# Rescheduling of the segment-softmax mask steps and the PE-side softmax work within the node loop

A Trainium2 kernel in raw Bass, reviewed for correctness before it was run.

## The reference

~~~python
import numpy as np
import jax
import jax.numpy as jnp
def _softmax(x, axis=-1):
    return jax.nn.softmax(x, axis=axis)
def _gelu(x):
    return jax.nn.gelu(x, approximate=True)
def _silu(x):
    return jax.nn.silu(x)
def _sigmoid(x):
    return jax.nn.sigmoid(x)
def _layernorm(x, axis=-1, eps=1e-05):
    m = jnp.mean(x, axis=axis, keepdims=True)
    v = jnp.var(x, axis=axis, keepdims=True)
    return (x - m) / jnp.sqrt(v + eps)
def _scatter_add(tgt, idx, src, axis=0):
    return tgt.at[idx].add(src)
def _segment_sum(src, seg, n):
    return jax.ops.segment_sum(src, seg, n)
kernel_name = 'mk_gnn_resnorm_d2_gnn_r64_eb349b'
def setup_inputs(seed: int=0):
    np.random.seed(seed)
    _w = jnp.asarray
    def _rec_inputs():
        import jax
        import jax.numpy as jnp
        _gk = jax.random.key(seed)
        x = -0.0003713 + 1 * jax.random.normal(jax.random.fold_in(_gk, 1), (50000, 256), jnp.float32)
        src = jax.random.randint(jax.random.fold_in(_gk, 2), (12500,), 0, 50000, jnp.int32)
        dst = jnp.minimum((50000 * jax.random.uniform(jax.random.fold_in(_gk, 3), (12500,)) ** 2.0).astype(jnp.int32), 49999)
        _o = jnp.argsort(dst, stable=True)
        src = src[_o]
        dst = dst[_o]
        edge_attr_64 = -8.4373e-05 + 1.00001 * jax.random.normal(jax.random.fold_in(_gk, 12), (12500, 64), jnp.float32)
        edge_weight = jax.random.uniform(jax.random.fold_in(_gk, 14), (12500,), jnp.float32, 0.0, 0.999998)
        node_type_100 = jax.random.randint(jax.random.fold_in(_gk, 15), (50000,), 0, 100, jnp.int32)
        return (x, src, dst, edge_attr_64, edge_weight, node_type_100)
    x, src, dst, edge_attr_64, edge_weight, node_type_100 = _rec_inputs()
    def _L0_gnn_setup():
        import jax, jax.numpy as jnp
        import numpy as np
        N = 50000
        M = 12500
        H = 8
        DK = 32
        DV = 32
        DE = 256
        INV_SQRT_DK = float(1.0 / np.sqrt(DK))
        key = jax.random.key(seed)
        k0, k1, k2, k3 = jax.random.split(key, 4)
        x = jax.random.normal(k0, (N, DE), dtype=jnp.float32)
        edge_index = jax.random.randint(k1, (2, M), 0, N, dtype=jnp.int64)
        qkv_out = (2 * DK + DV) * H
        W_qkv = jax.random.normal(k2, (qkv_out, DE), dtype=jnp.float32) / np.sqrt(DE).astype(np.float32)
        b_qkv = jnp.zeros((qkv_out,), dtype=jnp.float32)
        W_ff = jax.random.normal(k3, (DE, DV * H), dtype=jnp.float32) / np.sqrt(DV * H).astype(np.float32)
        b_ff = jnp.zeros((DE,), dtype=jnp.float32)
        return {'x': x, 'edge_index': edge_index, 'W_qkv': W_qkv, 'b_qkv': b_qkv, 'W_ff': W_ff, 'b_ff': b_ff}
    _L0_gnn_all = _L0_gnn_setup()
    _L0_gnn_in = {k: v for k, v in _L0_gnn_all.items() if k in ('W_qkv', 'b_qkv', 'W_ff', 'b_ff')}
    del _L0_gnn_all
    def _L1_gnn_setup():
        import jax, jax.numpy as jnp
        import numpy as np
        N = 50000
        E = 12500
        C = 256
        RBF = 64
        NUM_SPECIES = 100
        CUTOFF = 5.0
        key = jax.random.key(seed)
        ks = jax.random.split(key, 10)
        node_z = jax.random.randint(ks[0], (N,), 0, NUM_SPECIES)
        node_feats = jax.random.normal(ks[1], (N, C), dtype=jnp.float32)
        senders = jax.random.randint(ks[2], (E,), 0, N)
        receivers = jnp.sort(jax.random.randint(ks[3], (E,), 0, N))
        edge_weight = jax.random.uniform(ks[4], (E,), dtype=jnp.float32)
        edge_feats = jax.random.normal(ks[5], (E, RBF), dtype=jnp.float32)
        embed_table = jax.random.normal(ks[6], (NUM_SPECIES, C), dtype=jnp.float32)
        lim_dp = float(np.sqrt(6.0 / (RBF + C)))
        W_dist = jax.random.uniform(ks[7], (RBF, C), minval=-lim_dp, maxval=lim_dp, dtype=jnp.float32)
        b_dist = jnp.zeros((C,), dtype=jnp.float32)
        lim_cb = float(np.sqrt(6.0 / (2 * C + C)))
        W_comb = jax.random.uniform(ks[8], (2 * C, C), minval=-lim_cb, maxval=lim_cb, dtype=jnp.float32)
        b_comb = jnp.zeros((C,), dtype=jnp.float32)
        return {'node_z': node_z, 'node_feats': node_feats, 'senders': senders, 'receivers': receivers, 'edge_weight': edge_weight, 'edge_feats': edge_feats, 'embed_table': embed_table, 'W_dist': W_dist, 'b_dist': b_dist, 'W_comb': W_comb, 'b_comb': b_comb}
    _L1_gnn_all = _L1_gnn_setup()
    _L1_gnn_in = {k: v for k, v in _L1_gnn_all.items() if k in ('embed_table', 'W_dist', 'b_dist', 'W_comb', 'b_comb')}
    del _L1_gnn_all
    return {'x': x, 'src': src, 'dst': dst, 'edge_attr_64': edge_attr_64, 'edge_weight': edge_weight, 'node_type_100': node_type_100, 'L0_gnn_W_qkv': _L0_gnn_in['W_qkv'], 'L0_gnn_b_qkv': _L0_gnn_in['b_qkv'], 'L0_gnn_W_ff': _L0_gnn_in['W_ff'], 'L0_gnn_b_ff': _L0_gnn_in['b_ff'], 'L1_gnn_embed_table': _L1_gnn_in['embed_table'], 'L1_gnn_W_dist': _L1_gnn_in['W_dist'], 'L1_gnn_b_dist': _L1_gnn_in['b_dist'], 'L1_gnn_W_comb': _L1_gnn_in['W_comb'], 'L1_gnn_b_comb': _L1_gnn_in['b_comb']}
def reference(x, src, dst, edge_attr_64, edge_weight, node_type_100, L0_gnn_W_qkv, L0_gnn_b_qkv, L0_gnn_W_ff, L0_gnn_b_ff, L1_gnn_embed_table, L1_gnn_W_dist, L1_gnn_b_dist, L1_gnn_W_comb, L1_gnn_b_comb):
    import jax
    import jax.numpy as jnp
    def _L0_gnn_ref(x, edge_index, W_qkv, b_qkv, W_ff, b_ff):
        import jax, jax.numpy as jnp
        import numpy as np
        N = 50000
        M = 12500
        H = 8
        DK = 32
        DV = 32
        DE = 256
        INV_SQRT_DK = float(1.0 / np.sqrt(DK))
        senders, receivers = (edge_index[0], edge_index[1])
        qkv = x @ W_qkv.T + b_qkv
        Q = qkv[:, :DK * H].reshape(N, H, DK)
        K = qkv[:, DK * H:2 * DK * H].reshape(N, H, DK)
        V = qkv[:, 2 * DK * H:].reshape(N, H, DV)
        att = jnp.einsum('mhd,mhd->mh', Q[receivers], K[senders]) * INV_SQRT_DK
        seg_max = jax.ops.segment_max(att, receivers, num_segments=N)
        e = jnp.exp(att - jax.lax.stop_gradient(seg_max)[receivers])
        denom = jax.ops.segment_sum(e, receivers, num_segments=N)[receivers]
        attention = jnp.where(denom > 0, e / denom, jnp.zeros_like(e))
        out = jax.ops.segment_sum(attention[:, :, None] * V[senders], receivers, num_segments=N)
        return out.reshape(N, H * DV) @ W_ff.T + b_ff
    def _L1_gnn_ref(node_z, node_feats, senders, receivers, edge_weight, edge_feats, embed_table, W_dist, b_dist, W_comb, b_comb):
        import jax, jax.numpy as jnp
        import numpy as np
        N = 50000
        E = 12500
        C = 256
        RBF = 64
        NUM_SPECIES = 100
        CUTOFF = 5.0
        cut = 0.5 * (jnp.cos(edge_weight * jnp.pi / CUTOFF) + 1.0)
        cut = cut * (edge_weight < CUTOFF).astype(jnp.float32)
        W = (edge_feats @ W_dist + b_dist) * cut[:, None]
        x_j = embed_table[node_z][senders]
        msgs = x_j * W
        agg = jax.ops.segment_sum(msgs, receivers, num_segments=node_feats.shape[0])
        out = jnp.concatenate([node_feats, agg], axis=1) @ W_comb + b_comb
        return out
    edge_index = jnp.stack([src, dst])
    x = _layernorm(x + _L0_gnn_ref(x, edge_index, L0_gnn_W_qkv, L0_gnn_b_qkv, L0_gnn_W_ff, L0_gnn_b_ff), axis=-1)
    x = _layernorm(x + _L1_gnn_ref(node_type_100, x, src, dst, edge_weight, edge_attr_64, L1_gnn_embed_table, L1_gnn_W_dist, L1_gnn_b_dist, L1_gnn_W_comb, L1_gnn_b_comb), axis=-1)
    return x
_drawn_inputs = setup_inputs
def setup_inputs(seed=0):
    import zlib
    import numpy as np
    out = dict(_drawn_inputs(seed))
    spreads = {'L0_gnn_b_qkv': (0.0, 0.296),
     'L0_gnn_b_ff': (0.0, 0.1),
     'L1_gnn_b_dist': (0.0, 0.324),
     'L1_gnn_b_comb': (0.0, 0.1)}
    factors = {'edge_weight': 8.0}
    for name, (base, spread) in spreads.items():
        noise = np.random.default_rng([zlib.crc32(name.encode()), seed]).standard_normal(out[name].shape)
        drawn = base * np.exp(spread * noise) if base else spread * noise
        out[name] = jnp.asarray(drawn.astype(out[name].dtype))
    for name, factor in factors.items():
        out[name] = (out[name] * factor).astype(out[name].dtype)
    return out
~~~

## The kernel before

This version passed the check below.

Parts that the change does not touch are left out, as marked.

~~~python
from contextlib import ExitStack
import concourse.bass as bass
from concourse import mybir
import numpy as np
P = 128
ALU = mybir.AluOpType
ACT = mybir.ActivationFunctionType
AX = mybir.AxisListType
F32 = mybir.dt.float32
BF16 = mybir.dt.bfloat16
I32 = mybir.dt.int32
F32R = mybir.dt.float32r
EPS = 1e-5
FAR = 1.0e30
SKIP = float(1 << 20)
CUTOFF = 5.0
def after(eng, sem, count):
    if count > 0:
        eng.wait_ge(sem, count)
def build(nc, x, src, dst, attr, weight, ntype, w_qkv, b_qkv, w_ff, b_ff, table, w_dist, b_dist, w_comb, b_comb, out):
    N, D = x.shape
    E, RBF = attr.shape
    SPECIES = table.shape[0]
    DC = D // P
    HD = 32
    HPC = P // HD
    SCALE = float(1.0 / np.sqrt(HD))
    ROWS = 4
    STEP = P * ROWS
    SLOTS = 4
    G = -(-N // STEP)
    REST = N - (G - 1) * STEP
    REST_J = 3
    REST_P = REST // REST_J
    assert REST_P * REST_J == REST and REST_P % 16 == 0 and REST_P <= P and G % 2 == 0
    EB = 2 * P
    B = -(-E // EB)
    T = 2 * B
    FULL_T, REST_E = divmod(E, P)
    TL = 7
    NCH = T // TL
    CH = TL * P
    H8 = D // HD
    RC = NCH * H8
    assert NCH * TL == T and RC <= P
    CHUNKS = 10
    CHUNK = E // CHUNKS
    assert CHUNK * CHUNKS == E
    assert T == FULL_T + 1 and B % 2 == 1 and T <= P
    LEAD = 9
    AFTER = LEAD + B
    ctx = ExitStack()
    def sb(name, shape, dt=F32):
        return ctx.enter_context(nc.sbuf_tensor(name, shape, dt))
    def sem(name):
        return ctx.enter_context(nc.semaphore(name))
    def sems(name):
        return [sem(f"{name}{i}") for i in range(2)]
    ps = ctx.enter_context(nc.psum_tensor("ps", [P, 8, 512], F32))
# ... lines 60 to 79 left out
    w_raw = raw.enter_context(nc.sbuf_tensor("w_raw", [P, 3 * DC + DC, D], F32))
# ... lines 81 to 106 left out
    zT = whole.enter_context(nc.sbuf_tensor("zT", [P, 2, DC, ROWS * P], F32))
# ... lines 108 to 110 left out
    stat = sb("stat", [P, SLOTS, ROWS, 6])
    mv = sb("mv", [P, SLOTS, ROWS, 2])
    sd1 = sb("sd1", [P, SLOTS, ROWS])
    r1 = sb("r1", [P, SLOTS, ROWS])
    yn = sb("yn", [P, SLOTS, ROWS * D])
    row_sum = sb("row_sum", [P, SLOTS, ROWS])
    junk = sb("junk", [P, ROWS, D])
    ss = sb("ss", [P, SLOTS, ROWS])
    sd2 = sb("sd2", [P, SLOTS, ROWS])
    r2 = sb("r2", [P, SLOTS, ROWS])
    on = sb("on", [P, SLOTS, ROWS * D])
    flags = sb("flags", [RC, 3])
    row4 = sb("row4", [1, 3, RC])
    thr, far = (sb(n, [1, 4, RC]) for n in ("thr", "far"))
    lr = sb("lr", [1, 2, RC + 2])
    cr = sb("cr", [1, 2, RC])
    carry = sb("carry", [RC, 2, 2])
    dch = sb("dch", [RC, CH + 2], I32)
    dcf = sb("dcf", [RC, CH + 2])
    v2, xd2, abc = (sb(n, [P, 2, 2, EB]) for n in ("v2", "xd2", "abc"))
    sbc, tybc = (sb(n, [P, 2, EB]) for n in ("sbc", "tybc"))
    at = sb("at", [P, 2, 2, RBF])
    sorting = ExitStack()
    def so(name, shape, dt=F32):
        return sorting.enter_context(nc.sbuf_tensor(name, shape, dt))
    pairs_i = so("pairs_i", [T, 2, P], I32)
    pairs_gt = so("pairs_gt", [T, P])
    descents = so("descents", [T, 1])
    dst_chunk = so("dst_chunk", [P, CHUNK], I32)
    place, less, tied, early_tied = (so(n, [P, CHUNK]) for n in ("place", "less", "tied", "early_tied"))
    s_dst, s_src, edge_i, rank_i = (so(n, [P, T], I32) for n in ("s_dst", "s_src", "edge_i", "rank_i"))
    s_wgt, dst_f, edge_f, rank = (so(n, [P, T]) for n in ("s_wgt", "dst_f", "edge_f", "rank"))
    part = so("part", [P, 1])
    m_rank, m_src, m_dst = (so(n, [P, 1], I32) for n in ("m_rank", "m_src", "m_dst"))
    m_wgt = so("m_wgt", [P, 1])
    m_attr = so("m_attr", [P, RBF])
    sorting.close()
    softmax = ExitStack()
    def sx(name, shape, dt=F32):
        return softmax.enter_context(nc.sbuf_tensor(name, shape, dt))
    same_c, next_c, first_c, last_c, neg_a, neg_b = (sx(n, [RC, CH]) for n in ("same_c", "next_c", "first_c", "last_c", "neg_a", "neg_b"))
    run_c, seg_c, ex_c, a_c = (sx(n, [RC, CH]) for n in ("run_c", "seg_c", "ex_c", "a_c"))
    softmax.close()
    last_pass = ExitStack()
    def lp(name, shape, dt=F32):
        return last_pass.enter_context(nc.sbuf_tensor(name, shape, dt))
    atc = lp("atc", [P, 2, RBF + 1])
    atT = lp("atT", [RBF + 1, EB])
    hot = lp("hot", [P, EB], F32R)
    emb, msg = (lp(n, [P, 2, EB]) for n in ("emb", "msg"))
    ev, num, zeT = (lp(n, [P, 2, 2, EB]) for n in ("ev", "num", "zeT"))
    agg = lp("agg", [P, 3, 2, EB])
    est = lp("est", [P, 2, 6])
    emv = lp("emv", [P, 2, 2])
    esd1, er1, ess, esd2, er2 = (lp(n, [P, 2]) for n in ("esd1", "er1", "ess", "esd2", "er2"))
    t2 = lp("t2", [P, 2, D])
    ye, oe = (lp(n, [P, 2, 2, D]) for n in ("ye", "oe"))
    ejunk = lp("ejunk", [P, 2, D])
    last_pass.close()
    xs, xd = (sb(n, [P, 2, 2, D]) for n in ("xs", "xd"))
    xs_hi, xs_lo, xd_hi, xd_lo = (sb(n, [P, 2, EB], F32R) for n in ("xs_hi", "xs_lo", "xd_hi", "xd_lo"))
    ze_hi, ze_lo = (z_lo[:, 0, c, :].rearrange("p (c n) -> p c n", c=2) for c in range(DC))
    xdT, vT = (sb(n, [P, 2, 2, EB]) for n in ("xdT", "vT"))
    qr, kr = (sb(n, [P, 2, EB]) for n in ("qr", "kr"))
    prod = sb("prod", [P, 2 * D])
    rest = sb("rest", [P, 13 * D])
    s_w = sem("weights_landed")
    s_rows = sem("edge_rows_landed")
    s_pad = sem("pads_set")
    s_const = sem("constants_set")
    s_lane = sem("lane_ready")
    s_id = sem("ident_ready")
    s_wchain = sem("weight_arithmetic")
    s_cm = sem("column_mean_ready")
    s_wready = sem("mix_weights_ready")
    s_wtp = sem("weight_transposed")
    s_wtc = sem("weight_copied")
    s_ef = sem("edge_rows_float")
    s_ep = sem("edge_columns_transposed")
    s_ec = sem("edge_columns_copied")
    s_sin = sem("cosine_ready")
# ... lines 192 to 264 left out
    c_flt = sem("chunk_receivers_float")
    c_mask = sem("chunk_masks_ready")
    c_neg = sem("chunk_offsets_ready")
    c_same = sem("same_receiver_stored")
    c_att = sem("chunk_scores_transposed")
    c_step = sem("chunk_steps_done")
    STEPS = ("flag0", "flag1", "flags", "running_maximum", "chunk_maximum", "flag_rows", "link0", "link1", "link2", "links", "far_links",
# ... lines 272 to 313 left out
    src_o = nc.dram_tensor("src_o", [E], I32).ap()
    dst_o = nc.dram_tensor("dst_o", [E], I32).ap()
    weight_o = nc.dram_tensor("weight_o", [E], F32).ap()
    attr_o = nc.dram_tensor("attr_o", [E, RBF], F32).ap()
    type_rows = nc.dram_tensor("type_rows", [T * P], F32).ap()
    xd_o = nc.dram_tensor("xd_o", [B, P, 2 * EB], F32).ap()
    v_o = nc.dram_tensor("v_o", [B, P, 2 * EB], F32).ap()
    a_o = nc.dram_tensor("a_o", [H8, T * P], F32).ap()
    same_o = nc.dram_tensor("same_o", [T * P], F32).ap()
# ... lines 323 to 335 left out
    def relaxed(g):
        return g < LEAD or g >= AFTER
    def split(g):
        return 3 if not relaxed(g + 1) else 2 if g < AFTER + B // 2 else 1
    def within(b):
        return 0 <= b < B
    def in_parts(g):
        return within(g - LEAD)
    def lows(g):
        return DC * min(max(g - LEAD, 0), B)
    def flat(a):
        return a.rearrange("p c n -> p (c n)")
    def own(eng, passed):
        eng.sem_inc(passed, 1)
    A, AB, C = 5, slice(5, 7), 7
    @block.sync
    def _(sp):
# ... lines 353 to 405 left out
        def chunk_load(t):
            if t == 0:
                sp.wait_ge(c_pad, 2)
                sp.dma_start(dch[0:H8, 1:CH + 2], row(dst_o, 0, CH + 1).to_broadcast([H8, CH + 1])).then_inc(c_dst, 16)
            elif t < NCH - 1:
                sp.dma_start(dch[H8 * t:H8 * (t + 1), :], row(dst_o, CH * t - 1, CH * (t + 1) + 1).to_broadcast([H8, CH + 2])).then_inc(c_dst, 16)
            else:
                n = E - (NCH - 1) * CH + 1
                sp.dma_start(dch[RC - H8:RC, 0:n], row(dst_o, E - n, E).to_broadcast([H8, n])).then_inc(c_dst, 16)
        def keep_values(b):
            par = b % 2
# ... lines 417 to 422 left out
        def same_store(t):
            sp.wait_ge(c_mask, 1)
            sp.dma_start(row(same_o, CH * t, CH * (t + 1)), same_c[H8 * t:H8 * t + 1, :]).then_inc(c_same, 16)
        type_blocks = type_rows.rearrange("(b n) -> b n", n=EB)
        def type_load(n):
# ... lines 428 to 458 left out
        for g in range(G):
# ... lines 460 to 466 left out
            if g == 5:
                attributes()
            b = g - LEAD
            if within(b - 1):
                keep_values(b - 1)
# ... lines 472 to 522 left out
    def _(pool):
# ... lines 524 to 532 left out
        pool.memset(ones_r[:].bitcast(F32), 1.0).then_inc(s_const, 1)
        pool.memset(dch[:, 0:CH + 1], -7).then_inc(c_pad, 1)
        pool.memset(dch[:, CH + 1:CH + 2], -9).then_inc(c_pad, 1)
        pool.wait_ge(s_const, 5)
        def move(t, e0):
# ... lines 538 to 545 left out
            for to, a in ((src_o.rearrange("(n a) -> n a", a=1), m_src), (dst_o.rearrange("(n a) -> n a", a=1), m_dst),
                          (weight_o.rearrange("(n a) -> n a", a=1), m_wgt), (attr_o, m_attr)):
                pool.indirect_dma_start(to, bass.IndirectOffsetOnAxis(m_rank[:], 0), a[:], None,
                                        bounds_check=E - 1, oob_is_err=False).then_inc(q_out, 16)
            pool.wait_ge(q_out, 64 * (t + 1))
# ... lines 551 to 595 left out
        def type_gather(t):
            pool.indirect_dma_start(ty[:, t, :], None, ntype_rows, bass.IndirectOffsetOnAxis(src_i[:, t:t + 1], 0)).then_inc(n_ty, 16)
        def receivers(n):
            par = n % 2
            after(pool, e_xdp, n - 1)
            for t in range(2):
                pool.indirect_dma_start(xd[:, par, t, :], None, x, bass.IndirectOffsetOnAxis(idx[:, n, 2 + t:3 + t], 0)).then_inc(e_g[par], 16)
        def senders(n):
            par = n % 2
            after(pool, e_xsp, n - 1)
            for t in range(2):
                pool.indirect_dma_start(xs[:, par, t, :], None, x, bass.IndirectOffsetOnAxis(idx[:, n, t:t + 1], 0)).then_inc(e_g[par], 16)
        def weigh(n):
            par = n % 2
# ... lines 610 to 618 left out
        def scatter(n):
            par = n % 2
            pool.wait_ge(e_oe, 2 * (n + 1))
            for t in range(2):
                pool.indirect_dma_start(out, bass.IndirectOffsetOnAxis(idx[:, n, 4 + t:5 + t], 0), oe[:, par, t, :], None,
                                        bounds_check=N - 1, oob_is_err=False).then_inc(e_sc[par], 16)
        z_add(2)
        for g in range(G):
            if inside(g + 3):
                z_add(g + 3)
            b = g - LEAD
            if within(b) and within(b + 2):
                receivers(b + 2)
# ... lines 632 to 638 left out
            if inside(g - 2) and relaxed(g - 1):
                final(g - 2)
            if g == LEAD - 4:
                pool.wait_ge(s_idx, 1)
            if g == LEAD - 4 or g == LEAD - 2:
                receivers((g + 4 - LEAD) // 2)
            if g == LEAD - 3 or g == LEAD - 1:
                senders((g + 3 - LEAD) // 2)
            if g == AFTER + 1:
                pool.wait_ge(c_mask, 1)
                pool.tensor_scalar(neg_a[:], same_c[:], FAR, -FAR, ALU.mult, ALU.add).then_inc(c_neg, 1)
            if g == AFTER + 2:
                pool.wait_ge(c_mask, 2)
                pool.tensor_scalar(neg_b[:], next_c[:], FAR, -FAR, ALU.mult, ALU.add).then_inc(c_neg, 1)
            if g == AFTER + 5:
                pool.wait_ge(c_mask, 3)
                pool.wait_ge(c_step, step["running_maximum"])
                pool.tensor_scalar(neg_a[:], first_c[:], FAR, -FAR, ALU.mult, ALU.add).then_inc(c_neg, 1)
            if g == AFTER + 6:
                pool.wait_ge(c_mask, 4)
                pool.wait_ge(c_step, step["chunk_maximum"])
                pool.tensor_scalar(neg_b[:], last_c[:], FAR, -FAR, ALU.mult, ALU.add).then_inc(c_neg, 1)
            if g == AFTER + 26:
                pool.wait_ge(n_ty, 16 * T)
# ... lines 663 to 681 left out
    def _(pe):
# ... lines 683 to 760 left out
        def v_product(b):
# ... lines 762 to 768 left out
            last.then_inc(e_vp, 1)
        def score_chunks():
            pe.wait_ge(e_att, B)
            pe.wait_ge(e_prod, B)
            pe.wait_ge(e_v, 2 * B)
            for g in range(TL):
                last = pe.transpose(ps[0:RC, A + g // 4, (g % 4) * P:(g % 4 + 1) * P], att[:, g * RC:(g + 1) * RC], ident[:])
            last.then_inc(c_att, 1)
        def chunk_ends(n):
            pe.wait_ge(c_step, step[("flags", "flag_rows", "chunk_sum")[n]])
            if n == 0:
                pe.wait_ge(e_q, B)
            else:
                pe.wait_ge(c_step, step[("", "chunk_maximum", "maximum_columns")[n]])
            of = [flags[:, k:k + 1] for k in range(3)] if n == 0 else [seg_c[:, CH - 1:CH], seg_c[:, 0:1]]
            for k, col in enumerate(of):
                last = mm(ps[0:1, C, k * P:k * P + RC], col, ident[0:RC, 0:RC], start=True, stop=True)
            last.then_inc(c_edge, 1)
        def carry_columns(n):
            pe.wait_ge(c_step, step["sum_carries" if n else "maximum_carries"])
            for k in range(2):
                last = mm(ps[0:RC, C, 3 * P + k:3 * P + k + 1], cr[0:1, k, :], one_col[0:1, :], start=True, stop=True)
            last.then_inc(c_colp, 1)
        def type_transposes():
            pe.wait_ge(n_tf, 1)
            pe.wait_ge(c_step, step["difference"])
            pe.transpose(ps[0:T, A, 0:P], tyf[:], ident[:]).then_inc(s_tyt, 1)
        FF, ZP, MIX, AGG, AT, EMB, WD = (0, 1), 2, 3, 4, 5, 6, 7
# ... lines 797 to 825 left out
                    hi, lo = (a[:, k, t * P:(t + 1) * P] for a in (ze_hi, ze_lo))
                    mm(bank(MIX)[:, t, :], hi, mix_hi[:, k, :], start=k == 0, stop=False)
                    mm(bank(MIX)[:, t, :], hi, mix_lo[:, k, :], start=False, stop=False)
                    last = mm(bank(MIX)[:, t, :], lo, mix_hi[:, k, :], start=False, stop=k == DC - 1)
            last.then_inc(e_mixp, 1)
        def aggregate(n):
            pe.wait_ge(e_agg, 2 * (n + 1))
            after(pe, e_t2, n)
            rows_product(bank(AGG), agg[:, n % 3], wc[:, DC:2 * DC, :], True).then_inc(e_aggp, 1)
        def attribute_columns(n):
            pe.wait_ge(e_atc, 3 * (n + 1))
            after(pe, e_atT, n)
            for t in range(2):
                last = pe.transpose(ps[0:RBF + 1, AT, t * P:(t + 1) * P], atc[:, t, :], ident[:])
            last.then_inc(e_atp, 1)
        def embedding(n):
            pe.wait_ge(e_hot, n + 1)
            after(pe, e_emb, n)
            for c in range(2):
                for k in range(2):
                    last = mm(bank(EMB)[:, c, :], tab2[:, k, c * P:(c + 1) * P], hot[0:SPECIES, :], start=k == 0, stop=k == 1)
            last.then_inc(e_embp, 1)
        def filters(n):
            pe.wait_ge(e_atT, n + 1)
            after(pe, e_msg, n)
            for c in range(2):
                last = mm(bank(WD)[:, c, :], wd[:, c * P:(c + 1) * P], atT[:], start=True, stop=True)
            last.then_inc(e_wdp, 1)
        x_transposes(0)
        pe.wait_ge(s_const, 2)
        pe.wait_ge(s_wchain, 7)
        for k in range(DC):
            last = mm(ps[:, 3, 0:D], ones_mean[:], wc[:, k, :], start=k == 0, stop=k == DC - 1)
        last.then_inc(s_cm, 1)
        pe.wait_ge(s_hs, 5)
        pe.wait_ge(o_desc, 1)
        mm(ps[0:1, C, 0:1], descents[:], one_col[0:T, :], start=True, stop=True).then_inc(o_sum, 1)
        pe.wait_ge(s_wready, 2)
        for g in range(G):
            b = g - LEAD
            if g == AFTER + 1:
                score_chunks()
            if g == AFTER + 4:
                chunk_ends(0)
            if g == AFTER + 7:
                chunk_ends(1)
            if g == AFTER + 9:
                carry_columns(0)
            if g == AFTER + 16:
                chunk_ends(2)
            if g == AFTER + 18:
                carry_columns(1)
            if g == AFTER + 33:
                type_transposes()
            if b == 0:
                pe.wait_ge(s_wtc, 6)
                pe.wait_ge(s_wlo, 4)
                pe.wait_ge(s_brow, 2)
            if within(b):
                columns(b)
            z_product(g, 0)
            if inside(g + 1):
                x_transposes(g + 1)
            if g == 3:
                edge_columns()
            if g == 6 or g == 7:
                weight_transposes(g - 6)
            if within(b):
                q_product(b)
                k_product(b)
                v_product(b)
            z_product(g, 1)
        pe.wait_ge(c_out, 16)
        pe.wait_ge(c_same, 16 * NCH)
        pe.wait_ge(s_tyc, 1)
        pe.wait_ge(s_tab, 2)
        pe.wait_ge(s_brow, 2)
        for i in range(-1, B + 2):
            if within(i + 1):
                attribute_columns(i + 1)
            if i == 1:
                pe.wait_ge(n_tc, 2 * G)
                pe.wait_ge(n_yy, 2 * G)
            if within(i - 1):
                ff(i - 1)
            if within(i - 2):
                z_rows(i - 2)
                aggregate(i - 2)
            if within(i + 1):
                embedding(i + 1)
            if within(i - 2):
                mix(i - 2)
            if within(i + 1):
                filters(i + 1)
    @block.scalar
    def _(act):
        def zT_copy(g):
            for c in range(DC):
                act.wait_ge(n_tp, 2 * g + c + 1)
                after(act, n_y, 2 * (g - 1))
                to = z_hi if in_parts(g) else zT
                act.activation(to[:, g % 2, c, :], ps[:, c, :], ACT.Identity, bias=bff_col[:, c:c + 1]).then_inc(n_tc, 1)
        def std1(g):
            q = g % SLOTS
            np_, nj = size(g)
            act.wait_ge(n_mv, g + 1)
            after(act, n_r1, g - SLOTS + 1)
            act.activation(sd1[0:np_, q, 0:nj], mv[0:np_, q, 0:nj, 1], ACT.Sqrt, bias=eps_col[0:np_, :]).then_inc(n_s1, 1)
        def squares(g, h):
            q = g % SLOTS
            np_, nj = size(g)
            after(act, n_s2, g)
            act.wait_ge(n_yy, 2 * g + h + 1)
            for j in range(2 * h, min(2 * h + 2, nj)):
                last = act.activation(junk[0:np_, j, :], yn[0:np_, q, j * D:(j + 1) * D], ACT.Square,
                                      scale=float(D ** -0.5), accum_out=ss[0:np_, q, j:j + 1])
            last.then_inc(n_ss, 1)
        def std2(g):
# ... lines 944 to 1016 left out
        def edge_squares(n):
# ... lines 1018 to 1020 left out
            for t in range(2):
                last = act.activation(ejunk[:, t, :], ye[:, par, t, :], ACT.Square, scale=float(D ** -0.5), accum_out=ess[:, t:t + 1])
            last.then_inc(e_ss, 1)
            act.wait_ge(e_ss, n + 1)
# ... lines 1025 to 1037 left out
        for g in range(G):
            b = g - LEAD
            if inside(g + 1):
                std1(g + 1)
# ... lines 1042 to 1099 left out
    def _(dve):
# ... lines 1101 to 1113 left out
        dve.wait_ge(s_wsum, 2)
        dve.tensor_scalar(wc_mean[:], wc_mean[:], 1.0 / D, None, ALU.mult).then_inc(s_wsum, 1)
        dve.tensor_scalar(bc_mean[:], bc_mean[:], 1.0 / D, None, ALU.mult).then_inc(s_wsum, 1)
        dve.wait_ge(s_wsum, 4)
        for c in range(2 * DC):
            dve.tensor_scalar(wc[:, c, :], wc[:, c, :], wc_mean[:, c:c + 1], None, ALU.subtract).then_inc(s_wchain, 1)
        dve.tensor_scalar(bc[:], bc[:], bc_mean[:], None, ALU.subtract).then_inc(s_wchain, 1)
        dve.wait_ge(s_wchain, 7)
        dve.wait_ge(s_cm, 1)
# ... lines 1123 to 1131 left out
        def compare(c, t):
            n = 5 * (c * T + t)
            d, e, r = (a[:, bass.ds(t, 1)] for a in (dst_f, edge_f, rank))
            dve.tensor_scalar(less[:], dst_chunk[:], d, None, ALU.is_lt).then_inc(q_step, 1)
            dve.tensor_scalar(tied[:], dst_chunk[:], d, None, ALU.is_equal).then_inc(q_step, 1)
            dve.wait_ge(q_step, n + 2)
            own(dve, s_dve_passed)
# ... lines 1139 to 1150 left out
        with dve.If(dve.value_load(unsorted[0:1, 0:1], min_val=0, max_val=E) > 1):
# ... lines 1152 to 1158 left out
            with dve.Fori(0, CHUNKS) as c:
                dve.wait_ge(q_chunk, 16 * (c + 1))
                own(dve, s_dve_passed)
                with dve.Fori(0, T) as t:
                    compare(c, t)
                dve.tensor_scalar(edge_f[:], edge_f[:], -float(CHUNK), None, ALU.add).then_inc(q_shift, 1)
                dve.wait_ge(q_shift, c + 1)
                own(dve, s_dve_passed)
# ... lines 1167 to 1173 left out
        def edge_cutoffs():
# ... lines 1175 to 1178 left out
            dve.wait_ge(s_echain, 1)
            dve.tensor_scalar(ct_i[:], ct[:, 0, :], 0.5 / CUTOFF, None, ALU.mult).then_inc(s_echain, 1)
            dve.wait_ge(s_echain, 2)
            dve.tensor_copy(ct[:, 1, :], ct_i[:]).then_inc(s_echain, 1)
# ... lines 1183 to 1190 left out
        def edge_indices():
            dve.wait_ge(s_sin, 1)
            dve.tensor_scalar(ct[:, 0, :], ct[:, 3, :], 0.5, 0.5, ALU.mult, ALU.add).then_inc(s_echain, 1)
            dve.tensor_tensor(ct[:, 1, :], cols[:, 1, :], cols[:, 2, :], ALU.is_equal).then_inc(s_echain, 1)
            dve.wait_ge(s_echain, 9)
            dve.scalar_tensor_tensor(out=cut[:], in0=pairs(cols[:, 3, :]), scalar=CUTOFF, in1=pairs(ct[:, 0, :]), op0=ALU.is_lt, op1=ALU.mult).then_inc(s_echain, 1)
            dve.scalar_tensor_tensor(out=idx[:, :, 4:6], in0=pairs(ct[:, 1, :]), scalar=SKIP, in1=pairs(cols[:, 1, :]), op0=ALU.mult, op1=ALU.add).then_inc(s_echain, 1)
            dve.tensor_scalar(src_i[:], cols[:, 0, :], 0.0, None, ALU.max).then_inc(s_echain, 1)
            for k in range(2):
                dve.tensor_scalar(idx[:, :, 2 * k:2 * k + 2], pairs(cols[:, k, :]), 0.0, None, ALU.max).then_inc(s_echain, 1)
            dve.wait_ge(s_echain, 14)
            dve.wait_ge(s_lane, 1)
# ... lines 1203 to 1243 left out
        def final(g):
# ... lines 1245 to 1248 left out
            for j in range(split(g), nj):
                last = dve.tensor_scalar(on[0:np_, q, j * D:(j + 1) * D], yn[0:np_, q, j * D:(j + 1) * D],
                                         r2[0:np_, q, j:j + 1], None, ALU.mult, ALU.add, accum_out=row_sum[0:np_, q, j:j + 1])
            last.then_inc(n_od, 1)
        def receiver_low(n):
# ... lines 1254 to 1271 left out
            dve.tensor_tensor(prod[:], ps[:, A, :], flat(qr), ALU.mult).then_inc(e_prod, 1)
            dve.wait_ge(e_prod, b + 1)
            heads = prod[:].rearrange("p (t h f) -> p t h f", t=2, f=HD)
            r, g = divmod(2 * b, TL)
            if g + 1 < TL:
                dve.tensor_reduce(by_chunk[:, r, g:g + 2, :], heads, AX.X, ALU.add).then_inc(e_att, 1)
            else:
                dve.tensor_reduce(by_chunk[:, r, g, :], heads[:, 0], AX.X, ALU.add)
                dve.tensor_reduce(by_chunk[:, r + 1, 0, :], heads[:, 1], AX.X, ALU.add).then_inc(e_att, 1)
        def weight_low(k):
            dve.wait_ge(s_wtc, 3 * (k + 1))
            dve.tensor_tensor(w_lo[:, k, 0:2 * D], ps[:, A, :], w_hi[:, k, 0:2 * D], ALU.subtract).then_inc(s_wlo, 1)
            dve.tensor_tensor(w_lo[:, k, 2 * D:3 * D], ps[:, A + 1, 0:D], w_hi[:, k, 2 * D:3 * D], ALU.subtract).then_inc(s_wlo, 1)
        def bias_parts():
            dve.wait_ge(s_blow, 2)
            dve.tensor_tensor(b_rows[HD:HD + 1], b_raw[HD:HD + 1], b_hi[HD:HD + 1], ALU.subtract).then_inc(s_brow, 1)
        def table_parts():
            dve.wait_ge(s_w, 16 * 7)
            dve.tensor_copy(tab2[:, 0, :], tab[:]).then_inc(s_tab, 1)
            dve.wait_ge(s_tab, 1)
            dve.tensor_tensor(tab2[:, 1, :], tab[:], tab2[:, 0, :], ALU.subtract).then_inc(s_tab, 1)
        scores_c = ps[0:RC, AB, :].rearrange("p a n -> p (a n)")[:, 0:CH]
        def in_rows(n, k):
            dve.wait_ge(c_edge, n + 1)
            src = ps[0:1, C, 0:k * P].rearrange("p (k n) -> p k n", n=P)[:, :, 0:RC].rearrange("p k (t h) -> p k h t", h=H8)
            for j in range(k):
                last = dve.tensor_copy(row4[0:1, j, :].rearrange("p (h t) -> p h t", h=H8), src[:, j])
            last.then_inc(c_step, 1)
            dve.wait_ge(c_step, step[("flag_rows", "maximum_rows", "sum_rows")[n]])
        def carries(n, link, first, op):
            dve.tensor_tensor_scan(out=lr[0:1, 0, 1:RC + 1], data0=link[0:1, 2, :], data1=row4[0:1, 0, :], initial=first, op0=op[0], op1=op[1]).then_inc(c_step, 1)
            dve.tensor_tensor_scan(out=lr[0:1, 1, 1:RC + 1][:, ::-1], data0=link[0:1, 3, ::-1], data1=row4[0:1, 1, ::-1], initial=first, op0=op[0], op1=op[1]).then_inc(c_step, 1)
            dve.wait_ge(c_step, step["sum_scans" if n else "maximum_scans"])
            for k in range(2):
                dve.tensor_tensor(cr[0:1, k, :].rearrange("p (t h) -> p h t", h=H8), lr[0:1, k, 2 * k:2 * k + RC].rearrange("p (h t) -> p h t", h=H8),
                                  link[0:1, k, :].rearrange("p (h t) -> p h t", h=H8), op[0]).then_inc(c_step, 1)
        def carry_in(n):
            dve.wait_ge(c_colp, n + 1)
            dve.tensor_copy(carry[:, n, :], ps[0:RC, C, 3 * P:3 * P + 2]).then_inc(c_step, 1)
            dve.wait_ge(c_step, step["sum_columns" if n else "maximum_columns"])
        def softmax_step(k):
            if k == -2:
                dve.wait_ge(c_dst, 16 * NCH)
                dve.tensor_copy(dcf[:], dch[:]).then_inc(c_flt, 1)
            elif k == 0:
                dve.wait_ge(c_flt, 1)
                dve.tensor_tensor(same_c[:], dcf[:, 1:CH + 1], dcf[:, 0:CH], ALU.is_equal).then_inc(c_mask, 1)
            elif k == 1:
                dve.tensor_tensor(next_c[:], dcf[:, 1:CH + 1], dcf[:, 2:CH + 2], ALU.is_equal).then_inc(c_mask, 1)
            elif k == 2:
                dve.tensor_scalar(first_c[:], dcf[:, 1:CH + 1], dcf[:, 1:2], None, ALU.is_equal).then_inc(c_mask, 1)
                dve.wait_ge(c_mask, 3)
                dve.tensor_copy(flags[:, 0:1], same_c[:, 0:1]).then_inc(c_step, 1)
                dve.tensor_copy(flags[:, 1:2], first_c[:, CH - 1:CH]).then_inc(c_step, 1)
                dve.tensor_copy(flags[:, 2:3], next_c[:, CH - 1:CH]).then_inc(c_step, 1)
            elif k == 3:
                dve.tensor_scalar(last_c[:], dcf[:, 1:CH + 1], dcf[:, CH:CH + 1], None, ALU.is_equal).then_inc(c_mask, 1)
            elif k == 4:
                dve.wait_ge(c_neg, 1)
                dve.wait_ge(c_att, 1)
                dve.tensor_tensor_scan(out=run_c[:], data0=neg_a[:], data1=scores_c, initial=-FAR, op0=ALU.add, op1=ALU.max).then_inc(c_step, 1)
            elif k == 5:
                dve.wait_ge(c_neg, 2)
                dve.wait_ge(c_step, step["running_maximum"])
                dve.tensor_tensor_scan(out=seg_c[:, ::-1], data0=neg_b[:, ::-1], data1=run_c[:, ::-1], initial=-FAR, op0=ALU.add, op1=ALU.max).then_inc(c_step, 1)
            elif k == 6:
                in_rows(0, 3)
                dve.tensor_copy(thr[0:1, 0, :], row4[0:1, 0, :]).then_inc(c_step, 1)
                dve.tensor_copy(thr[0:1, 1, :], row4[0:1, 2, :]).then_inc(c_step, 1)
                dve.tensor_tensor(thr[0:1, 2, :], row4[0:1, 0, :], row4[0:1, 1, :], ALU.mult).then_inc(c_step, 1)
                dve.tensor_tensor(thr[0:1, 3, :], row4[0:1, 2, :], row4[0:1, 1, :], ALU.mult).then_inc(c_step, 1)
            elif k == 7:
                dve.wait_ge(c_step, step["links"])
                dve.tensor_scalar(far[:], thr[:], FAR, -FAR, ALU.mult, ALU.add).then_inc(c_step, 1)
            elif k == 8:
                dve.wait_ge(c_step, step["far_links"])
                in_rows(1, 2)
                carries(0, far, -FAR, (ALU.add, ALU.max))
            elif k == 10:
                carry_in(0)
                dve.wait_ge(c_neg, 3)
                dve.scalar_tensor_tensor(out=run_c[:], in0=neg_a[:], scalar=carry[:, 0, 0:1], in1=seg_c[:], op0=ALU.add, op1=ALU.max).then_inc(c_step, 1)
            elif k == 11:
                dve.wait_ge(c_neg, 4)
                dve.wait_ge(c_step, step["maximum0"])
                dve.scalar_tensor_tensor(out=a_c[:], in0=neg_b[:], scalar=carry[:, 0, 1:2], in1=run_c[:], op0=ALU.add, op1=ALU.max).then_inc(c_step, 1)
            elif k == 12:
                dve.wait_ge(c_step, step["maximum"])
                dve.tensor_tensor(run_c[:], scores_c, a_c[:], ALU.subtract).then_inc(c_step, 1)
            elif k == 14:
                dve.wait_ge(c_ex, 1)
                dve.tensor_tensor_scan(out=run_c[:], data0=same_c[:], data1=ex_c[:], initial=0.0, op0=ALU.mult, op1=ALU.add).then_inc(c_step, 1)
            elif k == 15:
                dve.wait_ge(c_step, step["running_sum"])
                dve.tensor_tensor_scan(out=seg_c[:, ::-1], data0=next_c[:, ::-1], data1=run_c[:, ::-1], initial=0.0, op0=ALU.mult, op1=ALU.max).then_inc(c_step, 1)
            elif k == 17:
                in_rows(2, 2)
                carries(1, thr, 0.0, (ALU.mult, ALU.add))
            elif k == 19:
                carry_in(1)
                dve.scalar_tensor_tensor(out=run_c[:], in0=first_c[:], scalar=carry[:, 1, 0:1], in1=seg_c[:], op0=ALU.mult, op1=ALU.add).then_inc(c_step, 1)
            elif k == 20:
                dve.wait_ge(c_step, step["sum0"])
                dve.scalar_tensor_tensor(out=a_c[:], in0=last_c[:], scalar=carry[:, 1, 1:2], in1=run_c[:], op0=ALU.mult, op1=ALU.add).then_inc(c_step, 1)
            elif 21 <= k < 25:
                lo, hi = (k - 21) * (CH // 4), (k - 20) * (CH // 4)
                dve.wait_ge(c_step, step["sum"])
                last = dve.reciprocal(run_c[:, lo:hi], a_c[:, lo:hi])
# ... lines 1380 to 1415 left out
        def onehot(n):
            par = n % 2
            dve.wait_ge(e_tb[par], 16 * (n // 2 + 1))
            after(dve, e_embp, n)
            dve.tensor_scalar(hot[0:SPECIES, :], tybc[0:SPECIES, par, :], lane[0:SPECIES, 0:1], None, ALU.is_equal).then_inc(e_hot, 1)
        def edge_stats(n):
            dve.wait_ge(e_zp, n + 1)
# ... lines 1423 to 1450 left out
        for g in range(G):
            b = g - LEAD
            if inside(g - 1):
                y(g - 1, 1)
            if inside(g - 2) and relaxed(g - 1):
                rstd2(g - 2)
            if inside(g + 2):
                stats(g + 2)
            if within(b):
                receiver_low(b)
            y(g, 0)
            if within(b):
                source_low(b)
            if inside(g + 2):
                moments(g + 2)
            if inside(g + 1):
                rstd1(g + 1)
            if inside(g - 1) and not relaxed(g):
                rstd2(g - 1)
            if in_parts(g + 1):
                z_low(g + 1)
            if within(b):
                scores(b)
            if inside(g - 1) and not relaxed(g):
                if relaxed(g - 1):
                    dve.wait_ge(n_od, g - 1)
                final(g - 1)
            if g == 2:
                edge_floats()
            if g == 3:
                edge_cutoffs()
            if g == 5:
                edge_indices()
            if g == 6 or g == 7:
                weight_low(g - 6)
            if g == 7:
                bias_parts()
            if g == 4:
                dve.wait_ge(s_mix, 2)
                for k in range(DC):
                    dve.tensor_tensor(mix_lo[:, k, :], w_mix[:, k, :], mix_hi[:, k, :], ALU.subtract).then_inc(s_mix, 1)
            if g == LEAD + 30:
                table_parts()
            softmax_step(g - AFTER)
        rstd2(G - 2)
        y(G - 1, 1)
        rstd2(G - 1)
        dve.wait_ge(c_out, 16)
        dve.wait_ge(c_same, 16 * NCH)
        for i in range(-2, B + 3):
            if within(i):
                sums(i)
                messages(i)
            if within(i - 3):
                edge_rstd2(i - 3)
            if within(i - 1):
                edge_z(i - 1)
            if within(i + 2):
                onehot(i + 2)
            if within(i - 2):
                edge_stats(i - 2)
                edge_y(i - 2)
    ctx.close()
_INS = ["x", "src", "dst", "edge_attr_64", "edge_weight", "node_type_100", "L0_gnn_W_qkv", "L0_gnn_b_qkv", "L0_gnn_W_ff",
        "L0_gnn_b_ff", "L1_gnn_embed_table", "L1_gnn_W_dist", "L1_gnn_b_dist", "L1_gnn_W_comb", "L1_gnn_b_comb"]
def kernel(**inputs):
    import numpy as _np
    import concourse.bacc as _bacc
    from concourse import mybir as _mybir
    from concourse.bass_utils import run_bass_kernel_spmd as _run
    nc = _bacc.Bacc("TRN2", target_bir_lowering=False, num_devices=1)
    arrays, args = {}, []
    for name in _INS:
        a = _np.ascontiguousarray(inputs[name])
        arrays[f"in_{name}_dram"] = a
        args.append(nc.dram_tensor(f"in_{name}_dram", a.shape, _mybir.dt.from_np(a.dtype), kind="ExternalInput").ap())
    out = nc.dram_tensor("out_dram", inputs["x"].shape, _mybir.dt.float32, kind="ExternalOutput").ap()
    build(nc, *args, out)
    r = _run(nc, [arrays], core_ids=[0])
    return r.results[0]["out_dram"]
~~~

## The change

The four receiver masks and the float conversion of the receiver chunks move from the trips around `AFTER` into spaced trips of the edge phase, through the table `MASKS`. The two mask `tensor_scalar` instructions gain an accumulator output, which keeps VectorE out of the 2-port mode that would block GpSimd. On TensorE the softmax transposes and carry products move behind `z_product(g, 1)`, so a wait for them no longer delays the node products of the same trip.

~~~diff
--- before.py
+++ after.py
@@ -147,8 +147,9 @@
     sorting.close()
     softmax = ExitStack()
     def sx(name, shape, dt=F32):
         return softmax.enter_context(nc.sbuf_tensor(name, shape, dt))
+    mask_sum = sx("mask_sum", [RC, 2])
     same_c, next_c, first_c, last_c, neg_a, neg_b = (sx(n, [RC, CH]) for n in ("same_c", "next_c", "first_c", "last_c", "neg_a", "neg_b"))
     run_c, seg_c, ex_c, a_c = (sx(n, [RC, CH]) for n in ("run_c", "seg_c", "ex_c", "a_c"))
     softmax.close()
     last_pass = ExitStack()
@@ -862,22 +863,8 @@
         mm(ps[0:1, C, 0:1], descents[:], one_col[0:T, :], start=True, stop=True).then_inc(o_sum, 1)
         pe.wait_ge(s_wready, 2)
         for g in range(G):
             b = g - LEAD
-            if g == AFTER + 1:
-                score_chunks()
-            if g == AFTER + 4:
-                chunk_ends(0)
-            if g == AFTER + 7:
-                chunk_ends(1)
-            if g == AFTER + 9:
-                carry_columns(0)
-            if g == AFTER + 16:
-                chunk_ends(2)
-            if g == AFTER + 18:
-                carry_columns(1)
-            if g == AFTER + 33:
-                type_transposes()
             if b == 0:
                 pe.wait_ge(s_wtc, 6)
                 pe.wait_ge(s_wlo, 4)
                 pe.wait_ge(s_brow, 2)
@@ -894,8 +881,22 @@
                 q_product(b)
                 k_product(b)
                 v_product(b)
             z_product(g, 1)
+            if g == AFTER + 1:
+                score_chunks()
+            if g == AFTER + 4:
+                chunk_ends(0)
+            if g == AFTER + 7:
+                chunk_ends(1)
+            if g == AFTER + 9:
+                carry_columns(0)
+            if g == AFTER + 16:
+                chunk_ends(2)
+            if g == AFTER + 18:
+                carry_columns(1)
+            if g == AFTER + 33:
+                type_transposes()
         pe.wait_ge(c_out, 16)
         pe.wait_ge(c_same, 16 * NCH)
         pe.wait_ge(s_tyc, 1)
         pe.wait_ge(s_tab, 2)
@@ -1308,8 +1309,9 @@
         def carry_in(n):
             dve.wait_ge(c_colp, n + 1)
             dve.tensor_copy(carry[:, n, :], ps[0:RC, C, 3 * P:3 * P + 2]).then_inc(c_step, 1)
             dve.wait_ge(c_step, step["sum_columns" if n else "maximum_columns"])
+        MASKS = {22: -2, 26: 0, 30: 1, 34: 2, 38: 3}
         def softmax_step(k):
             if k == -2:
                 dve.wait_ge(c_dst, 16 * NCH)
                 dve.tensor_copy(dcf[:], dch[:]).then_inc(c_flt, 1)
@@ -1318,15 +1320,15 @@
                 dve.tensor_tensor(same_c[:], dcf[:, 1:CH + 1], dcf[:, 0:CH], ALU.is_equal).then_inc(c_mask, 1)
             elif k == 1:
                 dve.tensor_tensor(next_c[:], dcf[:, 1:CH + 1], dcf[:, 2:CH + 2], ALU.is_equal).then_inc(c_mask, 1)
             elif k == 2:
-                dve.tensor_scalar(first_c[:], dcf[:, 1:CH + 1], dcf[:, 1:2], None, ALU.is_equal).then_inc(c_mask, 1)
+                dve.tensor_scalar(first_c[:], dcf[:, 1:CH + 1], dcf[:, 1:2], None, ALU.is_equal, ALU.add, accum_out=mask_sum[:, 0:1]).then_inc(c_mask, 1)
                 dve.wait_ge(c_mask, 3)
                 dve.tensor_copy(flags[:, 0:1], same_c[:, 0:1]).then_inc(c_step, 1)
                 dve.tensor_copy(flags[:, 1:2], first_c[:, CH - 1:CH]).then_inc(c_step, 1)
                 dve.tensor_copy(flags[:, 2:3], next_c[:, CH - 1:CH]).then_inc(c_step, 1)
             elif k == 3:
-                dve.tensor_scalar(last_c[:], dcf[:, 1:CH + 1], dcf[:, CH:CH + 1], None, ALU.is_equal).then_inc(c_mask, 1)
+                dve.tensor_scalar(last_c[:], dcf[:, 1:CH + 1], dcf[:, CH:CH + 1], None, ALU.is_equal, ALU.add, accum_out=mask_sum[:, 1:2]).then_inc(c_mask, 1)
             elif k == 4:
                 dve.wait_ge(c_neg, 1)
                 dve.wait_ge(c_att, 1)
                 dve.tensor_tensor_scan(out=run_c[:], data0=neg_a[:], data1=scores_c, initial=-FAR, op0=ALU.add, op1=ALU.max).then_inc(c_step, 1)
@@ -1490,9 +1492,12 @@
                 for k in range(DC):
                     dve.tensor_tensor(mix_lo[:, k, :], w_mix[:, k, :], mix_hi[:, k, :], ALU.subtract).then_inc(s_mix, 1)
             if g == LEAD + 30:
                 table_parts()
-            softmax_step(g - AFTER)
+            if g - LEAD in MASKS:
+                softmax_step(MASKS[g - LEAD])
+            if g >= AFTER + 4:
+                softmax_step(g - AFTER)
         rstd2(G - 2)
         y(G - 1, 1)
         rstd2(G - 1)
         dve.wait_ge(c_out, 16)
~~~

## The check

The check is the build for the chip, then a run in the instruction-level simulator with its race detector on. The run must end, and the outputs must be finite and agree with the reference within bounds. The ways it can end:

A. it passes
B. a data race: two accesses to the same memory (SBUF, PSUM or DRAM) that nothing orders, a PSUM bank conflict among them
C. a semaphore race: a wait that different increments can meet, or an increment or clear that is not ordered with a wait and can change what the wait sees
D. deadlock or hang: instructions wait on each other for ever, whether the build finds the cycle, the simulator stops, or the run times out
E. NaN or inf turns up in an output or on the way
F. wrong values: finite, but they differ from the reference by more than the check allows
G. a read of memory that was never written or still holds another tile's data, or an access out of bounds
H. the build refuses the kernel: no space, an operand or instruction that the hardware rules do not allow, or a check of the builder such as low-precision accumulation
I. the chip stops the program with an error

## The review, before the run

Constants: E = 12500, so B = 49, T = 98, NCH = 14, CH = 896, RC = 112. G = 98, LEAD = 9, AFTER = 58. The edge phase, with `within(b)` true, covers g = 9 to 57. The masks used to be written at g = 58 to 61. They are now written at g = 35, 39, 43 and 47, and `dcf` at g = 31.

**SBUF overlay (highest risk).** `same_c`, `next_c`, `first_c`, `last_c` and the new `mask_sum` are allocated in the `softmax` stack, which is closed at once. `last_pass` then opens and closes. After that, `xs, xd = (sb(n, [P, 2, 2, D]) ...)` and the tensors behind them take the freed space. Offsets from the common start, in bytes per partition:
- `xs` 0–4096, `xd` 4096–8192, `xs_hi` 8192–10240, `xs_lo` 10240–12288, `xd_hi` 12288–14336.
- `same_c` about 0–3584, `next_c` to 7168, `first_c` to 10752, `last_c` to 14336, each shifted slightly by `mask_sum`.

The masks therefore lie on the gather buffers and their split parts. The old schedule was safe because block 48, the last, is consumed at g = 57.

At g = 35, b = 26. Pool runs `receivers(b + 2)`, and its indirect DMAs keep filling `xs` and `xd` for blocks 27 and 28. TensorE still has `columns(27)` to run. DVE's `same_c` write waits only on `c_flt`, which DVE itself raised. No wait on `e_g` or `e_xsp` protects the bytes, and Pool's `after(pool, e_xsp, n - 1)` knows nothing of the mask. Both halves of `xs` are hit on partitions 0–111. `next_c` then hits `xd`, `first_c` hits `xs_hi`, and `last_c` hits `xs_lo` and `xd_hi`.

In the other direction, later gathers overwrite `same_c` before Pool reads it at AFTER + 1 and before the scans read it. The values would be wrong too, but the unordered accesses come first.

**Ordering lost through `c_mask`.** Pool's `neg_a` at AFTER + 1 waits for `c_mask` ≥ 1. That count used to imply that DVE had passed block 48. It is now met at g = 35, so it no longer protects `xd_lo` and `xdT`, which lie under `neg_a` and `neg_b`.

**Semaphore counts.** `c_mask` still rises in the order same, next, first, last. `c_step` still begins with the three flag increments and then `running_maximum`. The guard `g >= AFTER + 4` with the five `MASKS` entries runs every step exactly once. These are safe.

**`c_dst` at g = 31.** DVE now waits for all 14 `chunk_load` DMAs 25 trips earlier. The trips in which SP issues them are not shown. If SP issued them late, DVE would stall and the pipeline could lock. Trip 22 of the edge phase looks chosen to follow 14 loads, so this is a lesser doubt.

**PE order.** `chunk_ends(0)` at the end of g = 62 feeds `in_rows(0, 3)` at g = 64. `chunk_ends(1)` at 65 feeds 66, and `carry_columns(0)` at 67 feeds 68. `chunk_ends(2)` at 74 feeds 75, and `carry_columns(1)` at 76 feeds 77. `z_product(g, 1)` needs none of these results, so no cycle appears. Banks A and C are free of edge work by then.

**Operand form.** `ALU.is_equal, ALU.add, accum_out=...` with a second scalar of `None` matches the existing `final(g)` form. The SBUF page of the Trainium skill excludes the accumulator form of `tensor_scalar` from the 2-port modes, so the intent is sound. The mask values stay 0 or 1.

**Space and flags.** `mask_sum` adds 8 bytes before padding. The softmax stack needs about 36 KB, under the 44032 bytes that `xs` through `rest` cover. `dch`, `dcf` and `flags` are permanent buffers, so writing them early is safe.

**Least trusted place:** `softmax_step(MASKS[g - LEAD])` writing `same_c` while `xs` is live.

Chances: A 7%, B 80%, C 2%, D 5%, E 1%, F 3%, G 1%, H 1%, I 0%.
Forecast: B

## The result

The version failed with a data race.

~~~text
RaceCondition: Single-core race (core 0)
WRITE(same_c) without proper synchronization with prior op WRITE(xs) that updates gathers_landed0 to 944, but this WRITE only waited on gathers_landed0 >= 896. The prior op is SDMA packets on SWDGE queue 0 (qPoolDynamic) engines 0,1,2,3,4,5,6,7,8,9,10,11,12,13,14,15 (#153 on engine 0).
Prior Instruction I-2445 :  PL DMACopy out=[dt.float32@xs_set:[[1024, 128], [1, 256]]] in=[dt.float32@in_x_dram_set:[[256, 50000], [1, 256]], dt.int32@idx_set+168:[[294, 128], [1, 1]], R[Pool_last_index_2443]] queue=qPoolDynamic mode=Copy oob_is_err=True cce_op=AluOpType.bypass single_packet=False ant_dge_precooked=False  update:S[gathers_landed0]+=16
Current Instruction I-19076 : DVE TensorTensor wait:S[chunk_receivers_float]>=1 out=[dt.float32@same_c_set:[[896, 112], [1, 896]]] in=[dt.float32@dcf_set+1:[[898, 112], [1, 896]], dt.float32@dcf_set:[[898, 112], [1, 896]]] op=AluOpType.is_equal  update:S[chunk_masks_ready]++1
~~~

## The repair

A later version passed the same check. Against the failing version:

~~~diff
--- before.py
+++ after.py
@@ -142,21 +142,22 @@
     s_wgt, dst_f, edge_f, rank = (so(n, [P, T]) for n in ("s_wgt", "dst_f", "edge_f", "rank"))
     part = so("part", [P, 1])
     m_rank, m_src, m_dst = (so(n, [P, 1], I32) for n in ("m_rank", "m_src", "m_dst"))
     m_wgt = so("m_wgt", [P, 1])
     m_attr = so("m_attr", [P, RBF])
     sorting.close()
     softmax = ExitStack()
     def sx(name, shape, dt=F32):
         return softmax.enter_context(nc.sbuf_tensor(name, shape, dt))
+    neg_a, neg_b, run_c, seg_c, ex_c, a_c = (sx(n, [RC, CH]) for n in ("neg_a", "neg_b", "run_c", "seg_c", "ex_c", "a_c"))
+    under_edges = sx("under_edges", [RC, 7 * D])
+    same_c, next_c, first_c, last_c = (sx(n, [RC, CH]) for n in ("same_c", "next_c", "first_c", "last_c"))
     mask_sum = sx("mask_sum", [RC, 2])
-    same_c, next_c, first_c, last_c, neg_a, neg_b = (sx(n, [RC, CH]) for n in ("same_c", "next_c", "first_c", "last_c", "neg_a", "neg_b"))
-    run_c, seg_c, ex_c, a_c = (sx(n, [RC, CH]) for n in ("run_c", "seg_c", "ex_c", "a_c"))
     softmax.close()
     last_pass = ExitStack()
     def lp(name, shape, dt=F32):
         return last_pass.enter_context(nc.sbuf_tensor(name, shape, dt))
     atc = lp("atc", [P, 2, RBF + 1])
     atT = lp("atT", [RBF + 1, EB])
     hot = lp("hot", [P, EB], F32R)
     emb, msg = (lp(n, [P, 2, EB]) for n in ("emb", "msg"))
     ev, num, zeT = (lp(n, [P, 2, 2, EB]) for n in ("ev", "num", "zeT"))
@@ -166,21 +167,21 @@
     esd1, er1, ess, esd2, er2 = (lp(n, [P, 2]) for n in ("esd1", "er1", "ess", "esd2", "er2"))
     t2 = lp("t2", [P, 2, D])
     ye, oe = (lp(n, [P, 2, 2, D]) for n in ("ye", "oe"))
     ejunk = lp("ejunk", [P, 2, D])
     last_pass.close()
     xs, xd = (sb(n, [P, 2, 2, D]) for n in ("xs", "xd"))
     xs_hi, xs_lo, xd_hi, xd_lo = (sb(n, [P, 2, EB], F32R) for n in ("xs_hi", "xs_lo", "xd_hi", "xd_lo"))
     ze_hi, ze_lo = (z_lo[:, 0, c, :].rearrange("p (c n) -> p c n", c=2) for c in range(DC))
     xdT, vT = (sb(n, [P, 2, 2, EB]) for n in ("xdT", "vT"))
-    qr, kr = (sb(n, [P, 2, EB]) for n in ("qr", "kr"))
+    qr = sb("qr", [P, 2, EB])
     prod = sb("prod", [P, 2 * D])
-    rest = sb("rest", [P, 13 * D])
+    rest = sb("rest", [P, 15 * D])
     s_w = sem("weights_landed")
     s_rows = sem("edge_rows_landed")
     s_pad = sem("pads_set")
     s_const = sem("constants_set")
     s_lane = sem("lane_ready")
     s_id = sem("ident_ready")
     s_wchain = sem("weight_arithmetic")
     s_cm = sem("column_mean_ready")
     s_wready = sem("mix_weights_ready")
~~~

## Which parts matter

Each of these was run through the same check:

- only the part of the repair at lines 151 to 153 (from `mask_sum = sx("mask_sum", [RC, 2])`) of the failing version: failed with a data race ("RaceCondition: Single-core race (core 0) / WRITE(same_c) without proper synchronization with prior op READ(prod) which is DVE instruction #758, but this WRITE is only synchronized with DVE instructions through #757. / Prior Instruction I-19071 : DVE TensorReduce wait:S[qk_ready]>=27 out=[dt.float32@att_set+392:[[784, 128], [112, 2], [1, 8]]] in=[dt.float32@prod_set:[[512, 128], [32, 16], [1, 32]]] op=AluOpType.add axis=AxisListType.X  update:S[scores_ready]++1")
- only the part of the repair at lines 175 to 177 (from `qr, kr = (sb(n, [P, 2, EB]) for n in ("qr", "kr"))`) of the failing version: failed with a data race, as before

## Why

**The fault.** The change moves the mask steps into the edge phase but leaves the masks on memory that the edge phase uses. `softmax.close()` frees the softmax tensors when they have only just been allocated, and `last_pass` is closed likewise. `xs, xd = (sb(n, [P, 2, 2, D]) for n in ("xs", "xd"))` then takes the same bytes from the front. `same_c` (3584 bytes per partition) starts behind the small `mask_sum`, so it covers most of both halves of `xs` (4096 bytes).

Before the change `same_c` was written at g = AFTER = 58, one trip after the last edge block, 48. With `26: 0` in `MASKS` it is written at g = 9 + 26 = 35, while gathers into `xs` still go on.

**The numbers in the message.** Each block adds 64 to its parity's gather semaphore: two receiver and two sender gathers of 16.
- Even blocks 0 to 26 are 14 blocks, so 14 × 64 = 896. That is all DVE had waited for.
- For block 28 the receivers add 32 and the first sender gather 16, giving 944. Its index operand is `idx_set+168`, and 168 = 28 × 6 + 0. So it is `senders(28)` with t = 0, writing `xs[:, 0, 0, :]`.

The `same_c` instruction itself waits only on `chunk_receivers_float`, which DVE raised. Nothing orders it with that gather.

**Why a wait alone would not do.** `same_c` must last from g = 35 until Pool reads it for `neg_a` at AFTER + 1 and the sum scan reads it at k = 14. Gathers for blocks up to 48 would write over it in between. The masks need bytes that no edge tensor uses.

**The repair.** Two parts act together.
- The new allocation order puts six work tensors first (6 × 3584 = 21504), then the spacer `under_edges` (7 × 256 × 4 = 7168). `same_c` then starts at 28672, and the four masks end at 43008.
- `kr` is dropped (2048 bytes) and `rest` grows by the same 2048. `qr` and `prod` then end at 28672, and `rest` runs from 28672 to 44032. The masks and `mask_sum` fall wholly inside `rest`.

No shown line reads or writes `rest`. No other line had to change when `kr` went, so it was an unused buffer.

**What the part runs decide.** With the allocation order alone, xs to `kr` still fill 28672 bytes, so `same_c` lands on `prod`. The tool then reports a read of `prod` by a reduction into `att_set+392`. Since 392 = 3 × 112 + 7 × 8, this is g = 3, r = 7 in `scores`, so 2b = 52 and b = 26, the same trip. With the `kr` and `rest` lines alone, the masks stay at the front and the race comes back as before. Both parts are needed.

This is a cure. The bytes are no longer shared with live edge tensors, and the early schedule is unchanged.

**Not part of the fault.** The repair leaves the PE reordering, the `accum_out` form and the trips in `MASKS` as they were. Moving `mask_sum` to the end is not incidental: left in front it would shift the masks by a few bytes, still inside `rest`, but would itself lie on `xs`, and the mask steps at g = 43 and 47 write it while gathers into `xs` still go on (not run).

**Unsettled.** The tool stopped at the first race. By the same layout `next_c`, `first_c` and `last_c` would have met `xs`, `xd` and the split parts. No run shows those races, nor which wrong values would have come out.

## On a chip

It would do harm: later gathers overwrite `same_c` before the scans use it, and an early `same_c` write can spoil `xs` rows gathered for block 27 or 28 that the edge phase has not yet consumed. This rests on the layout in the code and on the Trainium skill's page "DMA: Bandwidth & Descriptors", by which only a completion semaphore tells that a DMA's data has landed. No chip run is shown.

## The review in hindsight

The forecast was right. The deciding step was laying the closed `softmax` stack over the tensors allocated after it and converting `MASKS` into trips: "At g = 35, b = 26", with `xs` still being filled for block 28. The tool names that write and a gather of that block.

One section stops short. "Ordering lost through `c_mask`" says rightly that `c_mask` ≥ 1, now met at g = 35, no longer protects the bytes under `neg_a`, but it does not ask whether another wait does. The repair keeps that wait and the early masks, puts `neg_a` at the front of the overlay on `xs`, and passes. Some other wait must order it there. A candidate is Pool's `final(g - 2)` in the same trip, ahead of `neg_a`; if it waits for DVE's `rstd2(57)`, made in DVE's trip 59, it would cover all of DVE's edge work. That wait lies in lines left out, so the point should have been marked as open.

## What to carry to other kernels

When work moves to an earlier phase, list each buffer it writes, find its byte range, and check which tensors share those bytes in the new phase. Buffers in a scope that is closed at once can share their bytes with whatever is allocated next, and the old schedule may have been their only protection. When moving such a buffer, compute the new offset to the byte: here the new allocation order alone moved `same_c` from `xs` onto `prod`. A wait before the write is not enough if the other tensor is written again before the last read.
